# A change to a kernel

A Trainium2 kernel in raw Bass. Each change is traced through the code before it is run; then its result is given, and at the end why.

## The inputs

From the reference program:

~~~python
kernel_name = 'mk_hybrid_d1_jaxref_r8_9e6b59'
~~~

The reference program's inputs, by name, type and shape:

~~~text
L0_attn_a_x: float32 [8, 256, 256]
L0_attn_a_w_qkv: float32 [256, 768]
L0_attn_a_w_out: float32 [256, 256]
L0_attn_a_q_gain: float32 [16]
L0_attn_b_key: float32 [2, 256, 256]
L0_attn_b_value: float32 [2, 256, 256]
L0_attn_b_Wqkv: float32 [768, 256]
L0_attn_b_Wproj: float32 [256, 256]
L0_attn_b_bproj: float32 [256]
L0_ffn_router_w: float32 [256, 64]
L0_ffn_router_bias: float32 [64]
L0_ffn_wg: float32 [64, 256, 64]
L0_ffn_wu: float32 [64, 256, 64]
L0_ffn_wd: float32 [64, 64, 256]
L0_ffn_swg: float32 [2, 256, 256]
L0_ffn_swu: float32 [2, 256, 256]
L0_ffn_swd: float32 [2, 256, 256]
~~~

## The kernel

This version passes the check below. Parts that the changes do not touch are left out, as marked.

~~~python
from contextlib import ExitStack
import numpy as np
import concourse.bass as bass
from concourse import mybir
F32 = mybir.dt.float32
BF16 = mybir.dt.bfloat16
I32 = mybir.dt.int32
U32 = mybir.dt.uint32
ALU = mybir.AluOpType
ACT = mybir.ActivationFunctionType
AX = mybir.AxisListType
P = 128
B, S, D = 8, 256, 256
NT = B * S // P
TB = S // P
GT = 4
GROUPS = NT // GT
KC = D // P
H, HD = 16, 16
VW = 32
E, FF, K = 64, 64, 4
SH = 512
SC = SH // P
# ... lines 24 to 36 left out
        self.sem, self.per_run = sem, per_run
# ... lines 38 to 40 left out
def pipeline(eng, items, depth, unroll, step):
    first = 2 * depth
    loops = (items - first) // unroll
    flags = lambda s: [0 <= s - d < items for d in range(depth + 1)]
    for s in range(first):
        step(s, s % unroll, flags(s))
    with eng.Fori(0, loops) as i:
        for j in range(unroll):
            step(i * unroll + (first + j), (first + j) % unroll, [True] * (depth + 1))
    for s in range(first + loops * unroll, items + depth):
        step(s, s % unroll, flags(s))
def build(nc, t):
    with ExitStack() as ctx:
        def sb(name, shape, dt=F32):
            return ctx.enter_context(nc.sbuf_tensor(name, shape, dt))
        def signal(name, per_run=0):
            return Signal(ctx.enter_context(nc.semaphore(name)), per_run)
        X = sb("X", [P, NT, D])
        stats = sb("stats", [P, NT, 6])
        mv = sb("mv", [P, NT, 2])
        ve = sb("ve", [P, NT])
        rstd = sb("rstd", [P, NT])
# ... lines 63 to 69 left out
        ident = sb("ident", [P, P])
        cb = sb("cb", [P, 5 * P], BF16)
        identb, mask_s, mask_t, ltri, onesb = (cb[:, i * P:(i + 1) * P] for i in range(5))
# ... lines 73 to 77 left out
        headsel = sb("headsel", [P, 2 * KC, P])
        cs = sb("cs", [P, 2, S])
        gain = sb("gain", [P, KC])
        wqk = [sb(f"wqk{r}", [P, KC, 2 * D]) for r in range(2)]
        wv = [sb(f"wv{r}", [P, KC, D]) for r in range(2)]
        wo = [sb(f"wo{r}", [P, KC, D]) for r in range(2)]
        bproj = sb("bproj", [P, D])
        rw = sb("rw", [P, KC, E])
        rb = sb("rb", [P, E])
        iot = sb("iot", [P, E])
        iotb = sb("iotb", [P, E], BF16)
        jcol = sb("jcol", [P, 1])
        swg = sb("swg", [P, KC, SH])
# ... lines 91 to 101 stand in the diff
        xnt_all = big[:, NT * D:].rearrange("p (c n) -> p c n", c=KC)
        y_all = big[:, NT * D:].rearrange("p (i d) -> p i d", i=NT)
        arena = sb("arena", [P, 12288])
# ... lines 105 to 113 left out
        gring = [big[:, NT * D + D * i:NT * D + D * (i + 1)] for i in range(GRING)]
        tmp = sb("tmp", [P, 8800])
# ... lines 116 to 132 left out
        nmx = [tmp[:, 128 + 4 * i:132 + 4 * i] for i in range(2)]
# ... lines 134 to 137 left out
        pairk = tmp[:, 3840:4096].bitcast(BF16).rearrange("p (a n) -> p a n", a=GT)
        msum = tmp[:, 256:320].bitcast(BF16)
        gk = tmp[:, 184:192]
        gs = tmp[:, 192:194]
        gr = tmp[:, 194:196]
        ex = tmp[:, 2304:2304 + NT * E].rearrange("p (i e) -> p i e", i=NT)
        prod = tmp[:, 512:1536]
        msk = [tmp[:, 3584 + 128 * i:3712 + 128 * i].bitcast(BF16) for i in range(2)]
        cum = [tmp[:, 1600:1632].bitcast(BF16), tmp[:, 320:352].bitcast(BF16)]
# ... lines 147 to 163 stand in the diff
        xdt = [tmp[:, 5120 + 512 * i:5632 + 512 * i].rearrange("p (c n) -> p c n", c=KC) for i in range(4)]
        eh = [tmp[:, 2048 + 128 * i:2176 + 128 * i] for i in range(4)]
        eth = [tmp[:, 3456 + 128 * i:3584 + 128 * i] for i in range(2)]
        eg = [tmp[:, 3712 + 128 * i:3840 + 128 * i] for i in range(2)]
        zero = sb("zero", [P, D])
        ps = [ctx.enter_context(nc.psum_tensor(f"ps{i}", [P, 512], F32)) for i in range(8)]
# ... lines 170 to 174 left out
        ve_ready, rstd_ready = signal("ve_ready", 2), signal("rstd_ready", 4)
# ... lines 176 to 187 left out
        both_ready = signal("both_ready")
        neg_out, neg_spread = signal("neg_out", 16), signal("neg_spread", 16)
        hot_in, hot_ready = signal("hot_in"), signal("hot_ready", 3)
# ... lines 191 to 203 stand in the diff
        sd_done, sx_added = signal("sd_done", 8), signal("sx_added", 8)
        fixed_in = [signal(f"fixed_in{i}", 80 * FIXED // FRING) for i in range(FRING // GROUP)]
        over_in = [signal(f"over_in{i}", 64 * FIXED // RING) for i in range(RING)]
# ... lines 207 to 211 left out
        g_in = [signal(f"g_in{i}", 16 * NT * K // GRING) for i in range(GRING)]
        g_used = signal("g_used", NT * K)
        bstat_done, baggr_done = signal("bstat_done"), signal("baggr_done")
        bve_ready, brstd_ready, stored = signal("bve_ready"), signal("brstd_ready"), signal("stored")
        FIRST = ("ident", "rotm", "headsum", "headsel", "cs", "gain", "wqk0", "wv0")
        CONSTS = [(cload, "cload"), (ident[:, :], "ident"), (rotm[:, :], "rotm"), (headsum[:, :], "headsum"), (headsel[:, :, :], "headsel"),
# ... lines 218 to 231 left out
        cum0, cum_half, disp = signal("cum0"), signal("cum_half", GROUPS), signal("disp")
        disp_base = [0]
# ... lines 234 to 272 left out
                    sp.dma_start(hot[KR + 8 * part:KR + 8 * part + 8, 8 * half:8 * half + 8], t["ident"][0:8, 0:8]).then_inc(hot_in.sem, 16)
# ... lines 274 to 334 left out
        def _(pool):
            pool.memset(mhalf[:, :], -0.5).then_inc(vpad.sem, 1)
            pool.wait_ge(vpad.sem, 1)
            def rsqrt_variance(run, n):
                pool.wait_ge(*ve_ready(run, n))
                for tiles in (slice(0, TB), slice(TB, NT)):
                    pool.tensor_tensor(rstd[:, tiles], ve[:, tiles], mhalf[:, tiles], ALU.pow).then_inc(rstd_ready.sem, 1)
            for r in range(2):
# ... lines 343 to 369 left out
                def spread_maxima(b, q):
                    pool.wait_ge(*neg_out(r, b * 2 + q + 1))
                    pool.wait_ge(*vb_ready(r, min(b + 2, B)))
                    pool.tensor_copy(qs[b % 3][KR:KM, 8 * q:8 * q + 8, :],
                                     negmax[KR:KM, q:q + 1, :].broadcast_to([KM - KR, 8, S])).then_inc(neg_spread.sem, 1)
                copy_v(0)
                copy_v(1)
                for s in range(B + 1):
# ... lines 378 to 383 left out
                    if s == 0:
                        for i in range(2):
                            pool.wait_ge(*parts_stored[i](r, 128 * B // 2))
# ... lines 387 to 399 stand in the diff
                    for k in range(K):
                        pool.indirect_dma_start(xd[:, :], bass.IndirectOffsetOnAxis(ap=slot[:, i, k:k + 1], axis=0),
                                                xn_all[:, i, :], None).then_inc(scattered.sem, 16)
                def load_rows(s):
# ... lines 404 to 406 left out
                    else:
                        pv = pool.value_load(te[0:1, over_pair(s // 2):over_pair(s // 2) + 1], min_val=0, max_val=EMPTY)
                        pool.dma_start(xpair[i], rows_of(xd, s), cond=(pv & 127) < E).then_inc(xd_in[i].sem, 16)
                def store_over(s):
                    pv = pool.value_load(te[0:1, over_pair(s // 2):over_pair(s // 2) + 1], min_val=0, max_val=EMPTY)
# ... lines 412 to 414 left out
                pool.wait_ge(*te_ready(r, 1))
                pool.wait_ge(*scattered(r, 16 * NT * K))
# ... lines 417 to 445 left out
        def _(pe):
            pe.wait_ge(consts_in.sem, 16 * len(FIRST))
            for r in range(2):
# ... lines 449 to 501 left out
                def scores(b, h):
# ... lines 503 to 506 left out
                    bank = score_bank(n)
                    for tt in range(TB):
                        keys = (tt + 1) * P if causal(r) else S
                        at = tt * P if causal(r) else tt * S
# ... lines 511 to 515 left out
                def probs(b, h):
# ... lines 517 to 522 left out
                    bank = ps[2 + h % 2]
# ... lines 524 to 597 left out
                if r == 1:
                    def turn_tile(b):
                        pe.wait_ge(yt1_ready.sem, max(b - 1, 0))
                        for tt in range(TB):
                            for c in range(KC):
                                mm = pe.transpose(ps[b % 2][:, c * S + tt * P:c * S + tt * P + P],
                                                  y_all[:, b * TB + tt, c * P:(c + 1) * P], ident[:, :])
                        mm.then_inc(yT1_done.sem, 1)
                    def project_tile(b):
                        pe.wait_ge(yt1_ready.sem, b + 1)
                        pe.wait_ge(x1_added.sem, max(b - 1, 0))
                        for tt in range(TB):
                            for c in range(KC):
                                mm = pe.matmul(ps[6 + b % 2][:, tt * D:(tt + 1) * D], ytb[b % 2][:, c * S + tt * P:c * S + tt * P + P],
                                               wo[r][:, c, :], start=(c == 0), stop=(c == KC - 1))
# ... lines 613 to 615 left out
                    for b in range(B):
                        if b + 1 < B:
                            turn_tile(b + 1)
# ... lines 619 to 691 stand in the diff
                    pe.wait_ge(*ext_ready(r, s - 1))
                    for tt in range(2):
                        for c in range(KC):
                            mm = pe.transpose(ps[s % 2][:, c * 2 * P + tt * P:c * 2 * P + tt * P + P],
                                              xpair[s % XRING][:, tt, c * P:(c + 1) * P], ident[:, :])
# ... lines 697 to 735 left out
        def _(act):
            def copy(dst, src):
                return act.activation(dst, src, ACT.Copy)
# ... lines 739 to 743 left out
            for r in range(2):
                barrier(act, "act")
                def project_step(s, i, has):
# ... lines 747 to 763 left out
                    for side in range(2):
                        if has[0]:
# ... lines 766 to 770 left out
                            act.activation(qr[i][:, side * 512:(side + 1) * 512], ps[1 + side][:, :], ACT.Copy,
                                           scale=HD ** -0.5 if r == 1 and side == 0 else 1.0).then_inc(qk_raw.sem, 1)
# ... lines 773 to 786 left out
                def second_part(n, k):
                    act.wait_ge(*res_ready(r, n + 1))
                    copy(pt[k][:, 1, :], res).then_inc(p2_ready.sem, 1)
# ... lines 790 to 793 left out
                def take_turned(b):
                    act.wait_ge(yT_done.sem, b + 1)
                    act.wait_ge(op_done.sem, b)
                    copy(yt, ps[6][:, :]).then_inc(yt_ready.sem, 1)
                def take_maxima(b, q):
                    act.wait_ge(*mT_done(r, b * 2 + q + 1))
                    act.wait_ge(*neg_spread(r, b * 2 + q - 1))
                    copy(negmax[KR:KM, q, :], ps[7][KR:KM, 0:S]).then_inc(neg_out.sem, 1)
                def take_group(b, g):
                    act.wait_ge(*pv_done(r, b * 4 + g + 1))
                    act.wait_ge(*oT_done(r, b * 4 + g - 1))
                    copy(ot[g % 2], ps[4][:, g % 2 * S:g % 2 * S + S]).then_inc(ot_ready.sem, 1)
                def exponent(b, h):
# ... lines 807 to 810 left out
                    act.activation(prob[h % 8][:, 0:n], ps[2 + h % 2][:, 0:n], ACT.Exp).then_inc(exp_ready.sem, 1)
# ... lines 812 to 826 left out
                if r == 1:
                    for b in range(B):
                        act.wait_ge(yT1_done.sem, b + 1)
                        act.wait_ge(op1_done.sem, max(b - 1, 0))
                        copy(ytb[b % 2], ps[b % 2][:, :]).then_inc(yt1_ready.sem, 1)
# ... lines 832 to 860 stand in the diff
                    act.wait_ge(*egu_done(r, j - 3))
                    copy(xdt[j % 4].rearrange("p c n -> p (c n)"), ps[j % 2][:, :]).then_inc(ext_ready.sem, 1)
                def first_results(j):
                    act.wait_ge(*ed_done(r, j + 1))
                    act.wait_ge(*y_out[j % YRING](r, 16 * (j // YRING)))
                    copy(ypair[j % YRING][:, 0, :], down_bank(j, 0)[:, 0:D]).then_inc(ya_ready.sem, 1)
                def tanh_gate(j):
                    act.wait_ge(*egu_done(r, j + 1))
                    act.wait_ge(*eg_ready(r, j - 1))
                    act.activation(eth[j % 2], ps[2 + j % 2][:, 0:P], ACT.Tanh, scale=0.5).then_inc(eth_ready.sem, 1)
# ... lines 871 to 890 left out
        def _(dve):
# ... lines 892 to 894 left out
            for i in range(NT):
                if i % (NT // 4) == 0:
                    dve.wait_ge(x_in[i // (NT // 4)].sem, 16)
                dve.bn_stats(stats[:, i, :], X[:, i, :]).then_inc(stat_b.sem, 1)
            dve.wait_ge(stat_b.sem, NT)
            for i in range(NT):
                dve.bn_aggr(mv[:, i, :], stats[:, i, :]).then_inc(stat_done.sem, 1)
# ... lines 902 to 911 left out
            def normalise(b, done):
                for tt in range(TB):
                    at = bass.ds(b * TB + tt, 1)
# ... lines 915 to 917 left out
            def combine(run, b, i):
                for m in range(TB * K):
# ... lines 920 to 924 left out
                    at = bass.ds(b * TB + tt, 1)
# ... lines 926 to 945 left out
            for r in range(2):
# ... lines 947 to 949 left out
                def project_step(s, i, has):
# ... lines 951 to 974 left out
                    if has[last]:
# ... lines 976 to 981 left out
                        if r == 1:
                            xb = X[:, bass.ds((s - 1) * TB, TB), :]
# ... lines 984 to 1014 left out
                def maximum(b, h):
                    bank = score_bank(b * H + h)
                    dve.wait_ge(*s1_done(r, b * H + h + 1))
                    if causal(r):
                        ins = dve.tensor_reduce(mx[:, :, h], bank[:, 0:3 * P].rearrange("p (a n) -> p a n", a=3), AX.X, ALU.max, negate=True)
                    else:
                        ins = dve.tensor_reduce(mx[:, 0:TB, h], bank[:, :].rearrange("p (t n) -> p t n", t=TB), AX.X, ALU.max, negate=True)
                    ins.then_inc(mx_ready.sem, 1)
                def split_maxima(b, q):
# ... lines 1024 to 1026 left out
                    hi, mid, lo = (mparts[:, q, :, 8 * k:8 * k + 8] for k in range(3))
# ... lines 1028 to 1039 left out
                    dve.tensor_tensor(lo, left, mid, ALU.subtract).then_inc(lo_ready.sem, 1)
                def add_out(s, added, out):
                    b = s - 1
                    xb = X[:, bass.ds(b * TB, TB), :]
                    dve.tensor_tensor(xb, xb, out[:, :].rearrange("p (t d) -> p t d", t=TB), ALU.add).then_inc(added.sem, 1)
                    dve.wait_ge(added.sem, s)
                    settle()
                    for tt in range(TB):
                        dve.bn_stats(stats[:, bass.ds(b * TB + tt, 1), :].rearrange("p a o -> p (a o)"),
                                     X[:, bass.ds(b * TB + tt, 1), :].rearrange("p a d -> p (a d)")).then_inc(stat_a.sem, 1)
# ... lines 1050 to 1065 left out
                if r == 1:
                    dve.wait_ge(bias_added.sem, B)
                    for b in range(B + 1):
                        if b < B:
                            dve.wait_ge(op1_done.sem, b + 1)
                            xb = X[:, b * TB:b * TB + TB, :]
                            dve.tensor_tensor(xb, xb, ps[6 + b % 2][:, :].rearrange("p (t d) -> p t d", t=TB), ALU.add).then_inc(x1_added.sem, 1)
                        if b >= 1:
                            dve.wait_ge(x1_added.sem, b)
                            for i in range((b - 1) * TB, b * TB):
                                dve.bn_stats(stats[:, i, :], X[:, i, :]).then_inc(stat_a.sem, 1)
                barrier(dve, "dve")
                dve.wait_ge(*stat_a(r, 2 * B))
                for i in range(NT):
                    dve.bn_aggr(mv[:, i, :], stats[:, i, :]).then_inc(stat_done.sem, 1)
                stat_at += NT
                dve.wait_ge(stat_done.sem, stat_at)
# ... lines 1083 to 1094 stand in the diff
                    dve.tensor_tensor(lb.rearrange("p (t e) -> p t e", t=GT), lg,
                                      rb[:, :].rearrange("p (a e) -> p a e", a=1).broadcast_to([P, GT, E]), ALU.add).then_inc(topk.sem, 1)
                    dve.wait_ge(*ex_ready(r, g - 1))
                    dve.tensor_reduce(nmx[g % 2], lg, AX.X, ALU.max, negate=True).then_inc(nmx_ready.sem, 1)
                    dve.wait_ge(topk.sem, c0 + 1)
                    for a in range(GT):
                        dve.max(m8[:, 8 * a:8 * a + 8], lb[:, a * E:(a + 1) * E]).then_inc(topk.sem, 1)
                    dve.wait_ge(topk.sem, c0 + 1 + GT)
                    for a in range(GT):
                        dve.max_index(i8[:, 8 * a:8 * a + 8], m8[:, 8 * a:8 * a + 8], lb[:, a * E:(a + 1) * E]).then_inc(topk.sem, 1)
# ... lines 1105 to 1117 stand in the diff
                    dve.wait_ge(*rank_done(r, g - 1))
                    dve.tensor_tensor(m, pairk[:, :, 0:E], pairk[:, :, E:2 * E], ALU.add).then_inc(msk_ready.sem, 1)
                    dve.wait_ge(*msk_ready(r, g + 1))
                    dve.sem_inc(lg_read.sem, 1)
                    dve.tensor_tensor(msum, msk[g % 2][:, 0:2 * E], msk[g % 2][:, 2 * E:4 * E], ALU.add).then_inc(msum_ready.sem, 1)
                    dve.wait_ge(*msum_ready(r, g + 1))
                    dve.tensor_tensor(cumh, cum[g % 2], msum[:, 0:E], ALU.add).then_inc(cum_half.sem, 1)
                    dve.wait_ge(*cum_half(r, g + 1))
                    dve.wait_ge(*rank_done(r, g))
                    dve.tensor_tensor(cum[(g + 1) % 2], cumh, msum[:, E:2 * E], ALU.add).then_inc(cum_ready.sem, 1)
                d = [0]
                def link(ins):
# ... lines 1130 to 1182 stand in the diff
                    dve.wait_ge(gate.sem, c0 + 2)
                    dve.tensor_reduce(gs, gk.rearrange("p (t k) -> p t k", t=TB), AX.X, ALU.add).then_inc(gate.sem, 1)
# ... lines 1185 to 1212 stand in the diff
                    dve.wait_ge(*eth_ready(r, j + 1))
                    dve.scalar_tensor_tensor(out=eg[j % 2], in0=eth[j % 2], scalar=1.0, in1=bank[:, 0:P],
                                             op0=ALU.add, op1=ALU.mult).then_inc(eg_ready.sem, 1)
                    dve.wait_ge(*eg_ready(r, j + 1))
                    dve.wait_ge(*ed_done(r, j - 3))
                    dve.scalar_tensor_tensor(out=eh[j % 4], in0=eg[j % 2], scalar=0.5, in1=bank[:, P:2 * P],
                                             op0=ALU.mult, op1=ALU.mult).then_inc(eh_ready.sem, 1)
                def second_results(j):
                    dve.wait_ge(*ed_done(r, j + 1))
                    dve.wait_ge(*y_out[j % YRING](r, 16 * (j // YRING)))
                    dve.tensor_copy(ypair[j % YRING][:, 1, :], down_bank(j, 1)[:, 0:D]).then_inc(yv_ready.sem, 1)
# ... lines 1224 to 1235 left out
def constants():
# ... lines 1237 to 1245 left out
    half = HD // 2
# ... lines 1247 to 1258 left out
    return dict(cload=cload, ident=eye, rotm=rotm, cs=cs, headsum=headsum, headsel=headsel,
                iot=np.tile(np.arange(E, dtype=np.float32), (P, 1)), jcol=np.arange(P, dtype=np.float32)[:, None])
# ... lines 1261 to 1295 left out
~~~

## The check

Each version is built for the chip and then run in the instruction-level simulator with its race detector on. The run must end, and the outputs must be finite and agree with the reference within bounds. A version can fail by a data race, a semaphore race, a deadlock, NaN or inf, wrong values, a read of memory that it has not written, or a refusal by the build. The simulator fills memory that was never written with NaN and refuses most reads of bytes that still belong to an earlier tile.

## Change 1, to the kernel above

~~~diff
--- before.py
+++ after.py
@@ -91,11 +91,9 @@
         swu = sb("swu", [P, KC, SH])
         swd = sb("swd", [P, SC, D])
         oh = sb("oh", [P, NT, K, E], BF16)
-        rank = sb("rank", [P, NT, E])
         comb = sb("comb", [P, NT, K])
         slot = sb("slot", [P, NT, K], I32)
         te = sb("te", [1, P // 2], I32)
-        eidx = sb("eidx", [P, NT, K])
         big = sb("big", [P, 2 * NT * D])
         v_all = big[:, 0:NT * D].rearrange("p (i h d) -> p i h d", i=NT, h=H)
         xn_all = big[:, 0:NT * D].rearrange("p (i d) -> p i d", i=NT)
@@ -147,17 +145,17 @@
         cumh = tmp[:, 352:384].bitcast(BF16)
         cnt_i = tmp[:, 1664:1728].bitcast(I32)
         ntf = tmp[:, 1728:1792]
-        incl = tmp[:, 1792:1856]
-        base = tmp[:, 1856:1920]
+        tiles = [tmp[:, 1792:1856], tmp[:, 1856:1920]]
         one64 = tmp[:, 1920:1984]
         cmp = tmp[:, 1984:2048]
         tef = tmp[:, 2048:2049]
+        slotf = tmp[:, 2052:2068]
+        owner = tmp[:, 2068:2072]
+        ends = [tmp[:, 2112:2176], tmp[:, 2176:2240]]
         duo = sb("duo", [1, P])[:, :]
-        slotf = tmp[:, 2052:2068]
-        slotmap = tmp[:, 4096:5120]
-        near, ov_i, rk_i = (tmp[:, 2068 + 16 * k:2084 + 16 * k].bitcast(I32) for k in range(3))
-        ov_f, rk_f, far = (tmp[:, 2116 + 16 * k:2132 + 16 * k] for k in range(3))
-        home = tmp[:, 2176:2240]
+        slotmap = tmp[:, 4096:4352].rearrange("p (i e) -> p i e", i=GT)
+        far = tmp[:, 4352:4608].rearrange("p (i e) -> p i e", i=GT)
+        old_at, new_at, moved, grown, limit = (tmp[:, 4608 + 64 * k:4672 + 64 * k] for k in range(5))
         sth = tmp[:, 5120:6144]
         sg = [tmp[:, 6144 + 1024 * i:7168 + 1024 * i].rearrange("p (c n) -> p c n", c=SC) for i in range(2)]
         ypair = [tmp[:, 512 * i:512 * i + 512].rearrange("p (t d) -> p t d", t=2) for i in range(YRING)]
@@ -191,13 +189,13 @@
         s2_done, exp_ready, pv_done = signal("s2_done", 128), signal("exp_ready", 128), signal("pv_done", 32)
         ot_ready, oT_done, rs_ready, y_ready = (signal(n, 32) for n in ("ot_ready", "oT_done", "rs_ready", "y_ready"))
         yT_done, yt_ready, op_done, x_added = (signal(n) for n in ("yT_done", "yt_ready", "op_done", "x_added"))
-        rn_ready, rT_done = signal("rn_ready", 16), signal("rT_done", 8)
+        rn_ready, rT_done = signal("rn_ready", GT), signal("rT_done", 8)
         lg_read = signal("lg_read", GROUPS)
         xnt_ready, gate = signal("xnt_ready", 8), signal("gate", 4 * B)
         lg_done, nmx_ready, ex_ready = signal("lg_done", GROUPS), signal("nmx_ready", GROUPS), signal("ex_ready", GROUPS)
         topk = signal("topk")
         msk_ready, rank_done, rank_out = signal("msk_ready", GROUPS), signal("rank_done", GROUPS), signal("rank_out", GROUPS)
-        cum_ready, cnt_done = signal("cum_ready", GROUPS), signal("cnt_done", 1)
+        cum_ready, rp_ready = signal("cum_ready", GROUPS), signal("rp_ready", NT - GT)
         slot_ready, tef_ready, teT_done, te_ready = signal("slot_ready", 4), signal("tef_ready", 1), signal("teT_done", 1), signal("te_ready", 1)
         zeroed, scattered = signal("zeroed"), signal("scattered", 16 * NT * K)
         gu_done, sth_ready, sga_ready, sg_ready = signal("gu_done", 16), signal("sth_ready", 16), signal("sga_ready", 16), signal("sg_ready", 16)
@@ -387,13 +385,13 @@
                         mark_heads(2)
                 pool.wait_ge(*neg_spread(r, 2 * B))
                 rsqrt_variance(r, 2 - r)
-                for i in range(NT):
-                    if i == 0 or i == TB:
-                        pool.wait_ge(*rstd_ready(r, 2 * (2 - r) - 1 + (i > 0)))
+                pool.wait_ge(*rstd_ready(r, 2 * (2 - r)))
+                for i in range(GT, NT):
                     pool.tensor_scalar(xn_all[:, i, :], X[:, i, :], mv[:, i, 0:1], rstd[:, i:i + 1],
-                                       ALU.subtract, ALU.mult).then_inc(rn_ready.sem, 1)
+                                       ALU.subtract, ALU.mult).then_inc(rp_ready.sem, 1)
                 pool.wait_ge(zeroed.sem, 16 * B)
-                pool.wait_ge(*rn_ready(r, NT))
+                pool.wait_ge(*rn_ready(r, GT))
+                pool.wait_ge(*rp_ready(r, NT - GT))
                 for i in range(NT):
                     if i % 4 == 0:
                         pool.wait_ge(*slot_ready(r, i // 4 + 1))
@@ -619,73 +617,78 @@
                         project_tile(b)
                 barrier(pe, "pe")
                 def turn_normal(b):
-                    pe.wait_ge(*rn_ready(r, b * TB + TB))
-                    pe.wait_ge(*xnt_ready(r, b - 1))
+                    if b < 2:
+                        pe.wait_ge(*rn_ready(r, b * TB + TB))
+                    else:
+                        pe.wait_ge(*rp_ready(r, b * TB + TB - GT))
+                    pe.wait_ge(*xnt_ready(r, b))
                     for tt in range(TB):
                         for c in range(KC):
-                            mm = pe.transpose(ps[6 + b % 2][:, c * S + tt * P:c * S + tt * P + P],
+                            mm = pe.transpose(ps[7][:, c * S + tt * P:c * S + tt * P + P],
                                               xn_all[:, b * TB + tt, c * P:(c + 1) * P], ident[:, :])
                     mm.then_inc(rT_done.sem, 1)
                 def logits(g):
                     pe.wait_ge(*xnt_ready(r, 2 * g + 2))
-                    pe.wait_ge(*lg_read(r, g - 1))
-                    pe.wait_ge(*nmx_ready(r, g - 1))
-                    pe.wait_ge(*ex_ready(r, g - 1))
+                    pe.wait_ge(*lg_read(r, g))
+                    pe.wait_ge(*nmx_ready(r, g))
+                    pe.wait_ge(*ex_ready(r, g))
                     for a in range(GT):
+                        at = a * E
                         for c in range(KC):
-                            mm = pe.matmul(ps[1 + g % 2][:, a * E:(a + 1) * E], xnt_all[:, c, (g * GT + a) * P:(g * GT + a + 1) * P],
+                            mm = pe.matmul(ps[5][:, at:at + E], xnt_all[:, c, (g * GT + a) * P:(g * GT + a + 1) * P],
                                            rw[:, c, :], start=(c == 0), stop=(c == KC - 1))
                     mm.then_inc(lg_done.sem, 1)
                 def ranks(g):
                     pe.wait_ge(*msk_ready(r, g + 1))
-                    pe.wait_ge(*cum_ready(r, g))
+                    pe.wait_ge(*cum_ready(r, g + 1))
                     pe.wait_ge(*rank_out(r, g))
                     for a in range(GT):
-                        at = ps[3][:, a * E:(a + 1) * E]
+                        at = ps[6][:, a * E:(a + 1) * E]
                         pe.matmul(at, ltri, msk[g % 2][:, a * E:(a + 1) * E], start=True, stop=False)
                         for earlier in range(a):
                             pe.matmul(at, onesb, msk[g % 2][:, earlier * E:(earlier + 1) * E], start=False, stop=False)
-                        mm = pe.matmul(at, onesb, cum[g % 2], start=False, stop=True)
-                    mm.then_inc(rank_done.sem, 1)
+                        pe.matmul(at, onesb, cum[g % 2], start=False, stop=True)
+                    pe.matmul(ps[6][:, GT * E:GT * E + E], onesb, cum[(g + 1) % 2], start=True, stop=True).then_inc(rank_done.sem, 1)
+                def shared_in(s, half):
+                    pe.wait_ge(*sg_ready(r, max(2 * s - 1 + half, 0)))
+                    pe.wait_ge(*xnt_ready(r, s + 1))
+                    for w, bank in ((swg, ps[half]), (swu, ps[2 + half])):
+                        for j in range(2):
+                            ch = half * 2 + j
+                            for c in range(KC):
+                                mm = pe.matmul(bank[:, j * S:(j + 1) * S], w[:, c, ch * P:(ch + 1) * P],
+                                               xnt_all[:, c, s * S:s * S + S], start=(c == 0), stop=(c == KC - 1))
+                    mm.then_inc(gu_done.sem, 1)
+                def shared_out(s):
+                    pe.wait_ge(*sg_ready(r, s * 2 + 2))
+                    pe.wait_ge(*sx_added(r, s))
+                    for tt in range(TB):
+                        for ch in range(SC):
+                            mm = pe.matmul(ps[4][:, tt * D:(tt + 1) * D], sg[s % 2][:, ch, tt * P:(tt + 1) * P],
+                                           swd[:, ch, :], start=(ch == 0), stop=(ch == SC - 1))
+                    mm.then_inc(sd_done.sem, 1)
                 turn_normal(0)
                 turn_normal(1)
                 logits(0)
-                for g in range(GROUPS):
-                    if g + 1 < GROUPS:
-                        turn_normal(2 * g + 2)
-                        turn_normal(2 * g + 3)
-                        logits(g + 1)
-                    ranks(g)
-                pe.wait_ge(*cum_ready(r, GROUPS))
-                pe.matmul(ps[4][:, 0:E], onesb, cum[0], start=True, stop=True).then_inc(cnt_done.sem, 1)
-                pe.wait_ge(*xnt_ready(r, B))
-                pe.wait_ge(*ex_ready(r, GROUPS))
-                pe.wait_ge(*nmx_ready(r, GROUPS))
-                pe.wait_ge(*lg_read(r, GROUPS))
-                pe.wait_ge(*rank_out(r, GROUPS))
-                def shared_step(s, i, has):
-                    for half in range(2):
-                        if has[0]:
-                            pe.wait_ge(*sg_ready(r, s * 2 + half if half == 0 else s * 2))
-                            for w, bank in ((swg, ps[half]), (swu, ps[2 + half])):
-                                for j in range(2):
-                                    ch = half * 2 + j
-                                    for c in range(KC):
-                                        mm = pe.matmul(bank[:, j * S:(j + 1) * S], w[:, c, ch * P:(ch + 1) * P],
-                                                       xnt_all[:, c, bass.ds(s * S, S)], start=(c == 0), stop=(c == KC - 1))
-                            mm.then_inc(gu_done.sem, 1)
-                    if isinstance(s, int) and s == 0:
+                turn_normal(2)
+                turn_normal(3)
+                for s in range(B + 1):
+                    if s < B:
+                        shared_in(s, 0)
+                    if s >= 1:
+                        shared_out(s - 1)
+                    if s in (1, 2):
+                        turn_normal(2 * s + 2)
+                        turn_normal(2 * s + 3)
+                    if s < B:
+                        shared_in(s, 1)
+                    if s in (0, 1, 2, 4):
+                        ranks(min(s, 3))
+                    if s < 3:
+                        logits(s + 1)
+                    if s == 5:
                         pe.wait_ge(*tef_ready(r, 1))
-                        pe.transpose(ps[5][0:1, 0:P], tef, ident[:, :]).then_inc(teT_done.sem, 1)
-                    if has[1]:
-                        pe.wait_ge(*sg_ready(r, s * 2))
-                        pe.wait_ge(*sx_added(r, s - 1))
-                        for tt in range(TB):
-                            for ch in range(SC):
-                                mm = pe.matmul(ps[4][:, tt * D:(tt + 1) * D], sg[1 - i][:, ch, tt * P:(tt + 1) * P],
-                                               swd[:, ch, :], start=(ch == 0), stop=(ch == SC - 1))
-                        mm.then_inc(sd_done.sem, 1)
-                pipeline(pe, B, 1, 2, shared_step)
+                        pe.transpose(ps[6][0:1, 3 * P:4 * P], tef, ident[:, :]).then_inc(teT_done.sem, 1)
                 barrier(pe, "pe")
                 def turn_rows(s):
                     pe.wait_ge(*xd_in[s % XRING](r, 16 * (s // XRING + 1)))
@@ -832,29 +835,28 @@
                 barrier(act, "act")
                 def keep_turned(b):
                     act.wait_ge(*rT_done(r, b + 1))
-                    copy(xnt_all[:, :, b * S:b * S + S], ps[6 + b % 2][:, :].rearrange("p (c n) -> p c n", c=KC)).then_inc(xnt_ready.sem, 1)
-                keep_turned(0)
-                keep_turned(1)
-                for g in range(GROUPS):
-                    if g + 1 < GROUPS:
-                        keep_turned(2 * g + 2)
-                        keep_turned(2 * g + 3)
+                    copy(xnt_all[:, :, b * S:b * S + S], ps[7][:, :].rearrange("p (c n) -> p c n", c=KC)).then_inc(xnt_ready.sem, 1)
+                def exponents(g):
                     act.wait_ge(*nmx_ready(r, g + 1))
                     for a in range(GT):
-                        ins = act.activation(ex[:, g * GT + a, :], ps[1 + g % 2][:, a * E:(a + 1) * E],
-                                             ACT.Exp, bias=nmx[g % 2][:, a:a + 1])
+                        at = a * E
+                        ins = act.activation(ex[:, g * GT + a, :], ps[5][:, at:at + E], ACT.Exp, bias=nmx[g % 2][:, a:a + 1])
                     ins.then_inc(ex_ready.sem, 1)
-                    act.wait_ge(*rank_done(r, g + 1))
-                    copy(rank[:, g * GT:g * GT + GT, :],
-                         ps[3][:, 0:GT * E].rearrange("p (t e) -> p t e", t=GT)).then_inc(rank_out.sem, 1)
-                def shared_step(s, i, has):
-                    if has[0]:
-                        for half in range(2):
-                            act.wait_ge(*gu_done(r, s * 2 + half + 1))
-                            act.wait_ge(*sg_ready(r, s * 2 + half - 1))
-                            act.activation(sth[:, half * 512:(half + 1) * 512], ps[half][:, :], ACT.Tanh,
-                                           scale=0.5).then_inc(sth_ready.sem, 1)
-                pipeline(act, B, 1, 2, shared_step)
+                def shared_tanh(s, half):
+                    act.wait_ge(*gu_done(r, s * 2 + half + 1))
+                    act.wait_ge(*sg_ready(r, max(s * 2 + half - 1, 0)))
+                    act.activation(sth[:, half * 512:(half + 1) * 512], ps[half][:, :], ACT.Tanh, scale=0.5).then_inc(sth_ready.sem, 1)
+                for b in range(4):
+                    keep_turned(b)
+                exponents(0)
+                for s in range(B):
+                    shared_tanh(s, 0)
+                    if s in (1, 2):
+                        keep_turned(2 * s + 2)
+                        keep_turned(2 * s + 3)
+                    if s in (1, 2, 4):
+                        exponents(min(s, 3))
+                    shared_tanh(s, 1)
                 barrier(act, "act")
                 def keep_rows(j):
                     act.wait_ge(*eT_done(r, j + 1))
@@ -1083,12 +1085,15 @@
                 make_rstd(r, 2 - r)
                 dve.memset(cum[0], 0.0).then_inc(cum0.sem, 1)
                 dve.memset(one64, 1.0).then_inc(cum0.sem, 1)
-                dve.wait_ge(cum0.sem, 2 * r + 2)
+                dve.memset(limit, float(P)).then_inc(cum0.sem, 1)
+                dve.memset(tiles[1], 0.0).then_inc(cum0.sem, 1)
+                dve.tensor_scalar(old_at, iot[:, :], float(P), None, ALU.mult).then_inc(cum0.sem, 1)
+                dve.wait_ge(cum0.sem, 5 * r + 5)
                 if r == 0:
                     dve.tensor_copy(iotb[:, :], iot[:, :]).then_inc(topk.sem, 1)
-                for g in range(GROUPS):
-                    c0 = 1 + 12 * (g + r * GROUPS)
-                    lg = ps[1 + g % 2][:, 0:GT * E].rearrange("p (t e) -> p t e", t=GT)
+                def pick(g):
+                    c0 = 1 + 11 * (g + r * GROUPS)
+                    lg = ps[5][:, 0:GT * E].rearrange("p (t e) -> p t e", t=GT)
                     ohg = oh[:, g * GT:g * GT + GT, :, :]
                     m = msk[g % 2].rearrange("p (t e) -> p t e", t=GT)
                     dve.wait_ge(*lg_done(r, g + 1))
@@ -1105,13 +1110,12 @@
                     dve.wait_ge(topk.sem, c0 + 1 + 2 * GT)
                     picked = i8.rearrange("p (t k) -> p t k", t=GT)[:, :, 0:K]
                     dve.tensor_copy(idxb.rearrange("p (t k) -> p t k", t=GT), picked).then_inc(topk.sem, 1)
-                    dve.tensor_copy(eidx[:, g * GT:g * GT + GT, :], picked).then_inc(topk.sem, 1)
-                    dve.wait_ge(topk.sem, c0 + 11)
+                    dve.wait_ge(topk.sem, c0 + 10)
                     dve.tensor_tensor(ohg.rearrange("p t k e -> p (t k) e"),
                                       iotb[:, :].rearrange("p (a e) -> p a e", a=1).broadcast_to([P, GT * K, E]),
                                       idxb.rearrange("p (a o) -> p a o", o=1).broadcast_to([P, GT * K, E]),
                                       ALU.is_equal).then_inc(topk.sem, 1)
-                    dve.wait_ge(topk.sem, c0 + 12)
+                    dve.wait_ge(topk.sem, c0 + 11)
                     oh2 = ohg.rearrange("p t k e -> p t (k e)")
                     dve.tensor_tensor(pairk, oh2[:, :, 0:2 * E], oh2[:, :, 2 * E:4 * E], ALU.add).then_inc(pairk_ready.sem, 1)
                     dve.wait_ge(*pairk_ready(r, g + 1))
@@ -1130,53 +1134,55 @@
                     d[0] += 1
                     ins.then_inc(disp.sem, 1)
                     dve.wait_ge(disp.sem, disp_base[0] + d[0])
-                dve.wait_ge(*cnt_done(r, 1))
-                link(dve.tensor_scalar(cnt_i, ps[4][:, 0:E], float(P - 1), None, ALU.add))
-                link(dve.tensor_single_scalar(cnt_i, cnt_i, 7, ALU.arith_shift_right))
-                link(dve.tensor_copy(ntf, cnt_i))
-                link(dve.tensor_scalar(ntf, ntf, -1.0, 0.0, ALU.add, ALU.max))
-                link(dve.tensor_tensor_scan(incl, one64, ntf, 0.0, ALU.mult, ALU.add))
-                link(dve.tensor_tensor(base, incl, ntf, ALU.subtract))
-                link(dve.tensor_scalar(base, base, float(B * S), None, ALU.mult))
-                link(dve.tensor_scalar(home, eidx[:, :, :].rearrange("p i k -> p (i k)"), float(P), None, ALU.mult))
-                dve.wait_ge(*rank_out(r, GROUPS))
-                sm = slotmap.rearrange("p (i e) -> p i e", i=NT)
-                link(dve.tensor_tensor(sm, rank[:, :, :], base.rearrange("p (a e) -> p a e", a=1).broadcast_to([P, NT, E]), ALU.add))
-                for q in range(4):
-                    for i in range(4):
-                        ii = 4 * q + i
-                        ins = dve.tensor_tensor(prod[:, i * 256:(i + 1) * 256].rearrange("p (k e) -> p k e", k=K), oh[:, ii, :, :],
-                                                sm[:, ii:ii + 1, :].broadcast_to([P, K, E]), ALU.mult)
+                def place(g):
+                    now, was = tiles[g % 2], tiles[(g + 1) % 2]
+                    end = ends[g % 2]
+                    over = lambda table: table.rearrange("p (a e) -> p a e", a=1).broadcast_to([P, GT, E])
+                    rank = ps[6][:, 0:GT * E].rearrange("p (i e) -> p i e", i=GT)
+                    dve.wait_ge(*rank_done(r, g + 1))
+                    link(dve.tensor_scalar(cnt_i, ps[6][:, GT * E:GT * E + E], float(P - 1), None, ALU.add))
+                    dve.tensor_tensor(far, rank, over(limit), ALU.is_ge)
+                    link(dve.tensor_single_scalar(cnt_i, cnt_i, 7, ALU.arith_shift_right))
+                    dve.tensor_tensor(slotmap, rank, over(old_at), ALU.add).then_inc(rank_out.sem, 1)
+                    link(dve.tensor_copy(ntf, cnt_i))
+                    link(dve.tensor_scalar(now, ntf, -1.0, 0.0, ALU.add, ALU.max))
+                    link(dve.tensor_tensor(grown, now, was, ALU.subtract))
+                    link(dve.tensor_tensor_scan(end, one64, grown, 0.0 if g == 0 else ends[(g + 1) % 2][:, E - 1:E], ALU.mult, ALU.add))
+                    link(dve.tensor_tensor(new_at, end, now, ALU.subtract))
+                    link(dve.tensor_scalar(new_at, new_at, float(P), float((E - 1) * P), ALU.mult, ALU.add))
+                    link(dve.tensor_tensor(moved, new_at, old_at, ALU.subtract))
+                    link(dve.tensor_tensor(far, far, over(moved), ALU.mult))
+                    dve.wait_ge(*rank_out(r, g + 1))
+                    link(dve.tensor_tensor(slotmap, slotmap, far, ALU.add))
+                    for a in range(GT):
+                        ins = dve.tensor_tensor(prod[:, a * 256:(a + 1) * 256].rearrange("p (k e) -> p k e", k=K), oh[:, g * GT + a, :, :],
+                                                slotmap[:, a:a + 1, :].broadcast_to([P, K, E]), ALU.mult)
                     link(ins)
                     link(dve.tensor_reduce(slotf, prod.rearrange("p (a e) -> p a e", e=E), AX.X, ALU.add))
-                    start = home[:, 16 * q:16 * q + 16]
-                    link(dve.tensor_copy(near, slotf))
-                    dve.tensor_single_scalar(ov_i, near, 11, ALU.arith_shift_right)
-                    link(dve.tensor_single_scalar(rk_i, near, B * S - 1, ALU.bitwise_and))
-                    dve.tensor_copy(ov_f, ov_i)
-                    link(dve.tensor_copy(rk_f, rk_i))
-                    dve.tensor_scalar(far, rk_f, float(P), None, ALU.is_ge)
-                    link(dve.tensor_scalar(ov_f, ov_f, float(P), float((E - 1) * P), ALU.mult, ALU.add))
-                    link(dve.tensor_tensor(ov_f, ov_f, start, ALU.subtract))
-                    dve.tensor_tensor(rk_f, rk_f, start, ALU.add)
-                    link(dve.tensor_tensor(ov_f, ov_f, far, ALU.mult))
-                    dve.tensor_tensor(slot[:, 4 * q:4 * q + 4, :].rearrange("p i k -> p (i k)"), ov_f, rk_f, ALU.add).then_inc(slot_ready.sem, 1)
-                    dve.wait_ge(*slot_ready(r, q + 1))
-                link(dve.tensor_scalar(cmp, incl, jcol[:, 0:1], None, ALU.is_le))
-                dve.tensor_reduce(tef, cmp, AX.X, ALU.add).then_inc(tef_ready.sem, 1)
-                dve.wait_ge(*teT_done(r, 1))
-                link(dve.tensor_copy(duo, ps[5][0:1, 0:P]))
-                two = duo.rearrange("p (m t) -> p m t", t=2)
-                link(dve.scalar_tensor_tensor(out=two[:, :, 0], in0=two[:, :, 1], scalar=128.0, in1=two[:, :, 0], op0=ALU.mult, op1=ALU.add))
-                dve.tensor_copy(te[:, :], two[:, :, 0]).then_inc(te_ready.sem, 1)
-                disp_base[0] += d[0]
+                    dve.tensor_copy(slot[:, 4 * g:4 * g + 4, :].rearrange("p i k -> p (i k)"), slotf).then_inc(slot_ready.sem, 1)
+                    link(dve.scalar_tensor_tensor(out=grown, in0=grown, scalar=0.0, in1=moved, op0=ALU.is_gt, op1=ALU.mult))
+                    dve.tensor_scalar(limit, now, float(P), float(P), ALU.mult, ALU.add)
+                    link(dve.tensor_tensor(old_at, old_at, grown, ALU.add))
+                    link(dve.tensor_scalar(cmp, end, jcol[:, 0:1], None, ALU.is_le))
+                    link(dve.tensor_reduce(owner[:, g:g + 1], cmp, AX.X, ALU.add))
+                    dve.wait_ge(*slot_ready(r, g + 1))
+                def name_tiles():
+                    link(dve.scalar_tensor_tensor(out=owner[:, 0:3], in0=owner[:, 0:3], scalar=float(E), in1=owner[:, 0:3],
+                                                  op0=ALU.is_lt, op1=ALU.mult))
+                    dve.tensor_reduce(tef, owner, AX.X, ALU.add).then_inc(tef_ready.sem, 1)
+                def share_tiles():
+                    dve.wait_ge(*teT_done(r, 1))
+                    link(dve.tensor_copy(duo, ps[6][0:1, 3 * P:4 * P]))
+                    two = duo.rearrange("p (m t) -> p m t", t=2)
+                    link(dve.scalar_tensor_tensor(out=two[:, :, 0], in0=two[:, :, 1], scalar=128.0, in1=two[:, :, 0], op0=ALU.mult, op1=ALU.add))
+                    dve.tensor_copy(te[:, :], two[:, :, 0]).then_inc(te_ready.sem, 1)
                 def gates(b):
                     c0 = b * 4 + r * (4 * B)
-                    ohb = oh[:, bass.ds(b * TB, TB), :, :].rearrange("p t k e -> p (t k) e")
+                    ohb = oh[:, b * TB:b * TB + TB, :, :].rearrange("p t k e -> p (t k) e")
                     pr = prod[:, 0:TB * K * E]
                     for tt in range(TB):
                         ins = dve.tensor_tensor(pr[:, tt * K * E:(tt + 1) * K * E].rearrange("p (k e) -> p k e", k=K), ohb[:, tt * K:(tt + 1) * K, :],
-                                                ex[:, bass.ds(b * TB + tt, 1), :].broadcast_to([P, K, E]), ALU.mult)
+                                                ex[:, b * TB + tt:b * TB + tt + 1, :].broadcast_to([P, K, E]), ALU.mult)
                     ins.then_inc(gate.sem, 1)
                     dve.wait_ge(gate.sem, c0 + 1)
                     dve.tensor_reduce(gk, pr.rearrange("p (a e) -> p a e", e=E), AX.X, ALU.add).then_inc(gate.sem, 1)
@@ -1185,28 +1191,65 @@
                     dve.wait_ge(gate.sem, c0 + 3)
                     dve.reciprocal(gr, gs).then_inc(gate.sem, 1)
                     dve.wait_ge(gate.sem, c0 + 4)
-                    dve.tensor_tensor(comb[:, bass.ds(b * TB, TB), :], gk.rearrange("p (t k) -> p t k", t=TB),
+                    dve.tensor_tensor(comb[:, b * TB:b * TB + TB, :], gk.rearrange("p (t k) -> p t k", t=TB),
                                       gr.rearrange("p (t o) -> p t o", o=1).broadcast_to([P, TB, K]), ALU.mult)
-                def shared_step(s, i, has):
-                    if has[0]:
-                        for half in range(2):
-                            lo, hi = half * 512, (half + 1) * 512
-                            dve.wait_ge(*sth_ready(r, s * 2 + half + 1))
-                            dve.scalar_tensor_tensor(out=sth[:, lo:hi], in0=sth[:, lo:hi], scalar=1.0, in1=ps[half][:, :],
-                                                     op0=ALU.add, op1=ALU.mult).then_inc(sga_ready.sem, 1)
-                            dve.wait_ge(*sga_ready(r, s * 2 + half + 1))
-                            if half == 0:
-                                dve.wait_ge(*sd_done(r, s - 1 if not isinstance(s, int) or s else 0))
-                            dve.scalar_tensor_tensor(out=sg[i][:, 2 * half:2 * half + 2, :].rearrange("p c n -> p (c n)"),
-                                                     in0=sth[:, lo:hi], scalar=0.5, in1=ps[2 + half][:, :],
-                                                     op0=ALU.mult, op1=ALU.mult).then_inc(sg_ready.sem, 1)
-                    if has[0]:
-                        gates(s)
-                    if has[1]:
-                        dve.wait_ge(*sd_done(r, s))
-                        xb = X[:, bass.ds((s - 1) * TB, TB), :]
-                        dve.tensor_tensor(xb, xb, ps[4][:, :].rearrange("p (t d) -> p t d", t=TB), ALU.add).then_inc(sx_added.sem, 1)
-                pipeline(dve, B, 1, 2, shared_step)
+                def shared_gate(s):
+                    for half in range(2):
+                        lo, hi = half * 512, (half + 1) * 512
+                        dve.wait_ge(*sth_ready(r, s * 2 + half + 1))
+                        dve.scalar_tensor_tensor(out=sth[:, lo:hi], in0=sth[:, lo:hi], scalar=1.0, in1=ps[half][:, :],
+                                                 op0=ALU.add, op1=ALU.mult).then_inc(sga_ready.sem, 1)
+                        dve.wait_ge(*sga_ready(r, s * 2 + half + 1))
+                        if half == 0:
+                            dve.wait_ge(*sd_done(r, max(s - 1, 0)))
+                        dve.scalar_tensor_tensor(out=sg[s % 2][:, 2 * half:2 * half + 2, :].rearrange("p c n -> p (c n)"),
+                                                 in0=sth[:, lo:hi], scalar=0.5, in1=ps[2 + half][:, :],
+                                                 op0=ALU.mult, op1=ALU.mult).then_inc(sg_ready.sem, 1)
+                def add_shared(s):
+                    dve.wait_ge(*sd_done(r, s + 1))
+                    xb = X[:, s * TB:s * TB + TB, :]
+                    dve.tensor_tensor(xb, xb, ps[4][:, :].rearrange("p (t d) -> p t d", t=TB), ALU.add).then_inc(sx_added.sem, 1)
+                for half in range(2):
+                    dve.wait_ge(*rstd_ready(r, 2 * (2 - r) - 1 + half))
+                    for i in range(half * TB, half * TB + TB):
+                        dve.tensor_scalar(xn_all[:, i, :], X[:, i, :], mv[:, i, 0:1], rstd[:, i:i + 1],
+                                          ALU.subtract, ALU.mult).then_inc(rn_ready.sem, 1)
+                pick(0)
+                shared_gate(0)
+                place(0)
+                pick(1)
+                shared_gate(1)
+                dve.wait_ge(*rp_ready(r, NT - GT))
+                add_shared(0)
+                place(1)
+                pick(2)
+                shared_gate(2)
+                add_shared(1)
+                place(2)
+                shared_gate(3)
+                add_shared(2)
+                pick(3)
+                shared_gate(4)
+                add_shared(3)
+                place(3)
+                name_tiles()
+                shared_gate(5)
+                add_shared(4)
+                share_tiles()
+                disp_base[0] += d[0]
+                gates(0)
+                gates(1)
+                shared_gate(6)
+                add_shared(5)
+                gates(2)
+                gates(3)
+                gates(4)
+                shared_gate(7)
+                add_shared(6)
+                gates(5)
+                gates(6)
+                gates(7)
+                add_shared(7)
                 barrier(dve, "dve")
                 def gated(j):
                     bank = ps[2 + j % 2]
~~~

### Trace

1. Hunks in order.
 - H1: drops `rank` and `eidx`.
 - H2: `incl/base` become `tiles` 1792–1920. Adds `owner` 2068–2072 and `ends` 2112–2240. `slotmap` shrinks to 4096–4352, `far` is 4352–4608, and `old_at..limit` is 4608–4928.
 - H3: `rn_ready` has GT per run, `cnt_done` goes, `rp_ready` has 12 per run.
 - H4: Pool normalises tiles 4..15 only.
 - H5: PE puts turns in ps[7], logits in ps[5], ranks in ps[6], shared work in ps[0..4] and `teT` in ps[6] columns 384–512, all unrolled.
 - H6: ACT is interleaved likewise and no longer copies ranks.
 - H7–H8: three more `cum0` increments; `pick` uses 11 `topk` counts.
 - H9–H10: `place`, `name_tiles`, `share_tiles`, `shared_gate`, `add_shared`, and a fixed DVE order.

2. Counts. `topk` per group: lb 1, max 4, max_index 4, idxb 1, oh 1, which is 11. With c0 = 1+11g the waits c0+1, +5, +9, +10, +11 match. `cum0`: five increments per run against `5 * r + 5`. `rn_ready` gets 4 and `rp_ready` gets NT−GT = 12. For b=2 PE waits `rp_ready` 2; for b=7 it waits 12. `rank_out` gets one per `place`, 4 per run. `disp_base[0] += d[0]` comes after the last `link`, in `share_tiles`. All balance.

3. Normalisation. Does DVE read `rstd` before it exists? It waits `rstd_ready(r, 2*(2-r)-1+half)`; half 0 covers tiles 0–1 (slice 0:TB), half 1 covers tiles 2–3 from the second slice. These are the old Pool values. `xn_all` aliases `v_all`, but DVE writes after `barrier(dve, "dve")` and after Pool's rstd, which Pool starts after `neg_spread(r, 2 * B)`. Does `add_shared(0)` change X under Pool's reads? `dve.wait_ge(*rp_ready(r, NT - GT))` stands before it, so no. The scatter reads tiles 0–3 after `rn_ready(r, GT)`.

4. Walk of the queues, in search of a cycle. PE: T0 T1 L0 T2 T3, SI(0,0) SI(0,1) ranks0 L1. DVE: xn, pick0 (lg_done 1), gate0, place0, pick1. ACT: K0–K3, E0, tanh(0,0), tanh(0,1). T2 and T3 wait only for Pool's `rp_ready` 2 and 4 and for xnt 2 and 3, then K2 and K3 run; E0 needs nmx 1 from pick0. gate0 gets sth 1 and 2. ranks0 needs msk 1, cum 1, rank_out 0; pick0 supplies both, since its cum write waits `rank_done(r, 0)`. L1 needs xnt 4, lg_read 1, nmx 1, ex 1, all present. pick1 waits rank_done 1, already met by place0.

5. Middle trip s=1. SI(1,0) needs sg_ready 1. SO0 needs sg_ready 2 and sx_added 0. T4 needs xnt 4; T5 needs K4, which ACT does after tanh(1,0). E1 needs nmx 2 from pick1, which precedes gate1 on DVE. tanh(1,1) follows SI(1,1) at sg 2. add0 gets sd_done 1; place1 gets ranks1, whose rank_out 1 came from place0. Then L2 at xnt 6 feeds pick2.

6. Trips s=2..5. gate2 needs sd_done 1, K6 K7, and E2 with nmx 3 (pick2 earlier). add1 gets SO1 (sg 4, sx 1). place2 gets ranks2. L3 needs xnt 8, lg_read 3, ex 3: met. gate3, add2 (SO2: sg 6, sx 2), pick3 (lg_done 4, rank_done 3 met), gate4: tanh(4,1) follows E3 with nmx 4 from pick3. add3, place3 with ranks3 after SI(4,1). `name_tiles` precedes gate5, so PE's `tef_ready` wait at s=5 is met. At s=8 SO7 needs sg 16 and sx 7; add6 stands before add7. No cycle.

7. PSUM. ps[6]: does the next ranks overwrite a live read? `rank_out` is raised by the slotmap add, after the linked count read and the `far` compare on the same queue; the Trainium skill's PSUM page calls VectorE's queue strict FIFO, so the compare has read before it. The page also says `first_mm` clears bits over the bank, not data; each rank column group ends before the next opens, and the total at 256–320 opens last, so nothing loses a partial sum. `teT` lands after `tef_ready`, when place3 has read everything. ps[5]: ACT's exponent waits nmx, issued after the lb add, so the two readers do not meet; the next logits wait nmx, ex and lg_read. ps[7]: turn b waits `xnt_ready(r, b)`, the copy of turn b−1. ps[0..3]: SI(s,half) waits sg 2s−1+half, the final read of that pair. ps[4]: SO(s) waits sx_added s.

8. SBUF rings. `sg[s%2]` is rewritten after sd_done(s−1), i.e. SO(s−2). `sth` is reused after sg 2s+half−1. cum[0] is rewritten in pick1 after rank_done 1, which covers both cum reads of ranks0, the added totals matmul included. `msk[0]` is rewritten in pick2 after rank_done 1. `ex` for gates(6) comes from E3: DVE has no direct ex 4 wait, but gate4 waits sth 10, which ACT raises after E3 in FIFO order; this closes.

9. DVE read-after-write, where the skill's Vector page says DRAIN does not make it safe. `far` is written without an increment, but the next `link` waits on a later instruction, and several links precede `far*moved`. The slotmap add has its own wait, `rank_out(r, g + 1)`. `limit` and `old_at` are followed by links; `slotf`, `end`, `grown`, `moved` are linked. The first `place` reads `tiles[1]`, `limit`, `old_at`, set before the `cum0` wait.

10. Values. Rank ρ in an expert whose overflow tiles grow from was to now: new tiles end at `end`, so the slot is E·P+(end−now+ρ/128−1)·P+ρ%128 = ρ + (end−now)·P + (E−1)·P, exactly `new_at`+ρ. Ranks below `limit` = (was+1)·P keep `old_at`. Example: count 100 to 300 in one group: now = 2, limit 128; ρ 100–127 go home, ρ 128–299 to the two new tiles. Afterwards limit = 384, and later ρ 300–383 use the updated `old_at`. With no growth `moved` may be non-zero, but no chosen rank reaches `limit`. Right.

11. Owners. For tile j before the group's segment every end exceeds j, so the count is 0; beyond it the count is 64, zeroed for groups 0–2; inside it the count is the expert. The sum is the expert, or 64 when unused. The carry `ends[...][:, E-1:E]` is a [P,1] scalar written one place earlier. Ordering by expert is lost; `te` still lists used tiles contiguously. The left-out expert loop could depend on ordering, though the printed condition `(pv & 127) < E` does not.

12. Space and overlaps. SBUF shrinks. `tmp` ranges 1792–2240, 2304–3328 (`ex`), 3584–4096 (msk, pairk), 4096–4928, and 5120 upward are disjoint. The homes of `lb`, `m8`, `i8`, `idxb` stand in left-out lines; only state kept across picks, such as `old_at`, would suffer from an overlap. Operands have at most one PSUM tensor each, and Pool touches none.

13. Weighing. No printed fault appears. The riskiest new access is ranks(g+1) overwriting ps[6] while DVE reads it; `pe.wait_ge(*rank_out(r, g))` closes it. The remainder is the unseen `tmp` names and the expert loop. The forecast is a pass.

Verdict before the run: it passes the check (chance of passing: 85 in 100).

### Result

The version passed the check. It also gave the right result on a Trainium2 chip.

## Why change 1 passed

A near version failed with a data race:

~~~text
PsumBankConflict: PSUM bank conflict (core 0): PE WRITE(ps5) and the earlier DVE READ(ps5) both use PSUM bank 5, partitions 0-31, and nothing orders them: the earlier instruction is DVE instruction #449 and engine PE is only synchronized with DVE instructions through #447.
Prior Instruction I-19394 : DVE TensorReduce wait:S[ex_ready]>=0 out=[dt.float32@tmp_set+128:[[8800, 128], [1, 4]]] in=[dt.float32@ps5_set:[[512, 128], [64, 4], [1, 64]]] op=AluOpType.max axis=AxisListType.X negate=True  update:S[nmx_ready]++1
[cut]
~~~

From that version to this one:

~~~diff
--- before.py
+++ after.py
@@ -630,9 +630,9 @@
                 def logits(g):
                     pe.wait_ge(*xnt_ready(r, 2 * g + 2))
-                    pe.wait_ge(*lg_read(r, g - 1))
-                    pe.wait_ge(*nmx_ready(r, g - 1))
-                    pe.wait_ge(*ex_ready(r, g - 1))
+                    pe.wait_ge(*lg_read(r, g))
+                    pe.wait_ge(*nmx_ready(r, g))
+                    pe.wait_ge(*ex_ready(r, g))
                     for a in range(GT):
-                        at = g % 2 * S + a * E
+                        at = a * E
                         for c in range(KC):
                             mm = pe.matmul(ps[5][:, at:at + E], xnt_all[:, c, (g * GT + a) * P:(g * GT + a + 1) * P],
@@ -676,6 +676,4 @@
                     if s < B:
                         shared_in(s, 0)
-                    if s == 0:
-                        logits(1)
                     if s >= 1:
                         shared_out(s - 1)
@@ -685,8 +683,8 @@
                     if s < B:
                         shared_in(s, 1)
-                    if s in (1, 2):
-                        logits(s + 1)
                     if s in (0, 1, 2, 4):
                         ranks(min(s, 3))
+                    if s < 3:
+                        logits(s + 1)
                     if s == 5:
                         pe.wait_ge(*tef_ready(r, 1))
@@ -842,5 +840,5 @@
                     act.wait_ge(*nmx_ready(r, g + 1))
                     for a in range(GT):
-                        at = g % 2 * S + a * E
+                        at = a * E
                         ins = act.activation(ex[:, g * GT + a, :], ps[5][:, at:at + E], ACT.Exp, bias=nmx[g % 2][:, a:a + 1])
                     ins.then_inc(ex_ready.sem, 1)
@@ -1096,5 +1094,5 @@
                 def pick(g):
                     c0 = 1 + 11 * (g + r * GROUPS)
-                    lg = ps[5][:, g % 2 * S:g % 2 * S + GT * E].rearrange("p (t e) -> p t e", t=GT)
+                    lg = ps[5][:, 0:GT * E].rearrange("p (t e) -> p t e", t=GT)
                     ohg = oh[:, g * GT:g * GT + GT, :, :]
                     m = msk[g % 2].rearrange("p (t e) -> p t e", t=GT)
~~~

Shared work now keeps `ps[0..4]` busy, so every logits group goes into bank `ps[5]`, where DVE and ACT read it. The riskiest point is PE starting group g+1 while group g is still being read.

The near version split the bank into halves with `at = g % 2 * S + a * E` and waited only for `nmx_ready(r, g - 1)`, `lg_read(r, g - 1)` and `ex_ready(r, g - 1)`. For `logits(1)` those counts at r = 0 ask for nothing. Its message names a PE write to ps5 against the DVE TensorReduce I-19394. That is the `nmx` reduce on columns 0 to 255, with PE synchronized only through #447 while the reduce is #449. The writer is likely `logits(1)`; the message does not name it. Disjoint columns do not help, because the message counts the bank and partitions. The skill's PSUM page gives the same rule: guard by bank × quadrant, not by address.

The passing version waits `pe.wait_ge(*nmx_ready(r, g))`, plus `lg_read` and `ex_ready` at g. Every DVE and ACT read of group g−1 is therefore finished before group g is written. With those waits one region suffices, hence `at = a * E`. The two readers are kept apart within a group by ACT's wait on `nmx_ready(r, g + 1)`. Across groups, DVE first reads group g after `lg_done(r, g + 1)`, and the matmuls behind that count waited for `ex_ready(r, g)`; DVE's own wait on `ex_ready(r, g - 1)` stands only after its first read of the bank.

`ps[6]` and `ps[7]` are held likewise by `rank_out(r, g)` and `xnt_ready(r, b)`.

The trace in hindsight. The forecast was right. Step 7 decided it: it notes that the exponent waits `nmx` and that "the next logits wait nmx, ex and lg_read", which is exactly what the near version lacked.

Step 13 ranked ps[6] as riskiest; that access is closed as it says, while the near run points to ps[5].

The pass settles two doubts that rested on left-out lines: the homes of `lb`, `m8`, `i8` and `idxb` in `tmp` (step 12), and the expert loop's tolerance of overflow tiles not ordered by expert (step 11), for the inputs tested. The chip result was also right.

To carry over. When consecutive groups are folded into one PSUM bank on the same quadrants, check that the PE write of group g waits for every DVE and ACT read of group g−1, even if the columns are disjoint; a wait one group behind is not enough there unless another wait covers those reads.
